# A change to a kernel

A Trainium2 kernel in raw Bass. Each change is traced through the code before it is run; then its result is given, and at the end why.

## The inputs

From the reference program:

~~~python
kernel_name = 'mk_conv_preact_d2_conv_nchw256_r4_79ef8e'
~~~

The reference program's inputs, by name, type and shape:

~~~text
x: float32 [8, 64, 16, 16]
L0_conv_Wq: float32 [64, 64]
L0_conv_Wk: float32 [64, 64]
L0_conv_Wv: float32 [64, 64]
L0_conv_off_w: float32 [144, 64, 3, 3]
L0_conv_off_b: float32 [144]
L0_conv_attn_w: float32 [72, 64, 3, 3]
L0_conv_attn_b: float32 [72]
L0_conv_Wo: float32 [64, 64]
L1_conv_p1_w: float32 [32, 64, 3, 3]
L1_conv_p1_b: float32 [32]
L1_conv_p2_w: float32 [32, 64, 3, 3]
L1_conv_p2_b: float32 [32]
L1_conv_p_w: float32 [64, 32, 3, 3]
L1_conv_p_gn_g: float32 [64]
L1_conv_p_gn_b: float32 [64]
L1_conv_c1_w: float32 [64, 64, 1, 1]
L1_conv_gn1_g: float32 [64]
L1_conv_gn1_b: float32 [64]
L1_conv_c2_w: float32 [64, 64, 3, 3]
L1_conv_c2_b: float32 [64]
~~~

## The kernel

This version passes the check below. Parts that the changes do not touch are left out, as marked.

~~~python
from contextlib import ExitStack
import numpy as np
import concourse.bass as bass
from concourse import mybir
ALU = mybir.AluOpType
ACT = mybir.ActivationFunctionType
F32 = mybir.dt.float32
F32R = mybir.dt.float32r
I32 = mybir.dt.int32
AX_X = mybir.AxisListType.X
N, C, H, W = 8, 64, 16, 16
HEADS, KS = 8, 3
K2 = KS * KS
HD = C // HEADS
CD = 32
P = 128
HALF = N // 2
DUO = 2
HW = H * W
PW = W + 2
NCH = 3 * K2 * HEADS
KHW = K2 * HEADS * W
EPS = 1e-5
LO_ROW = 32
STEP = 0.5 * (W - 1) * (2.0 / W)
CHUNKS = ((0, 2), (2, 4), (6, 4), (10, 4), (14, 2))
NC = len(CHUNKS)
XM = 4
CKM = K2 * XM * HEADS
CXM = XM * HEADS
CVM = XM * C
CONV_BANKS = ((1,), (0, 1), (0, 1), (0, 1), (0,))
WIN = 2
ND = 2 * WIN + 1
PADX = W - 1
VW = W + 2 * PADX
FULL = 2 * (W - 1) + 1
DX = [1, 2, 2, 2, 1]
ROWS = (2, 1, 3, 0, 4)
CELL0 = {2: 0, 1: 5, 3: 10, 0: 15, 4: 18}
CELLS = 21
GROUPS = ((0, 8, 2), (8, 15, 3), (15, 18, 4))
OWN_ROW = 4
APPLY = (4, 2, 1, 3, 0)
RANGES = ((0, 5), (5, 9), (9, PW))
BEFORE = (0, 1, 2, 0, 0)
BETWEEN = (3, 2, 2, 0, 0)
WARM_LOAD, WARM_START, WARM_CHUNK = 14, 18, (0, 0, 0, 16, 10)
WARM_IN = (5, 4, 0)
PARTS = 3
G0, G_IN, G_C1, G_P, NORMS = 0, 1, 3, 5, 7
C_GT = 0
C_GB = C_GT + 2 * P
C_GD = C_GB + P
C_RAMP = C_GD + P
C_ID = C_RAMP + 2 * W - 1
NCONST = C_ID + P
def shape_constants():
    c = np.zeros((P, NCONST), np.float32)
    i = np.arange(P)
    c[i, C_ID + i] = 1
    same_group = (i[:, None] % C) // 2 == (i[None, :] % C) // 2
    c[:, C_GB:C_GB + P] = 0.5 * (same_group & (i[:, None] // C == i[None, :] // C))
    c[:, C_GD:C_GD + P] = c[:, C_GB:C_GB + P] * np.where(i[:, None] == i[None, :], 1, -1)
    for half in range(2):
        c[:, C_GT + half * P:C_GT + (half + 1) * P] = 0.5 * (same_group & (i[:, None] // C == half))
    c[:, C_RAMP:C_RAMP + 2 * W - 1] = np.arange(1 - W, W)
    return c
def build(nc, x, consts, w_off, w_v, off_bias, w_o, w12, b12, wp, wc1, wc2, vecs, out):
    with ExitStack() as ctx:
        def sb(name, shape, dt=F32):
            return ctx.enter_context(nc.sbuf_tensor(name, shape, dt))
        def sem(name):
            return ctx.enter_context(nc.semaphore(name))
# ... lines 75 to 77 left out
        w12_s = sb("w12_s", [P, K2, C])
        wc1_s = sb("wc1_s", [P, C])
        wc2_s = sb("wc2_s", [P, K2, C])
        wp_s = sb("wp_s", [P, K2, 2, C])
        w_v_s = sb("w_v_s", [P, C])
        bias_s = sb("bias_s", [P, NCH])
        bias_r = sb("bias_r", [P, NCH], F32R)
        ones_r = sb("ones_r", [P, P], F32R)
        u = sb("u", [P, 3 * K2, W, HEADS])
        mod = sb("mod", [P, K2, W, HEADS])
        beyond = sb("beyond", [P, 2 * CKM])
        hat = sb("hat", [P, 2, ND, 2 * CKM])
        wy = sb("wy", [P, ND, CKM])
# ... lines 91 to 119 left out
        sq = sb("sq", [P, NORMS, N])
        ab = sb("ab", [P, NORMS, 4, N])
        half_pow = sb("half_pow", [P, N])
        x1 = sb("x1", [P, HALF, HW])
        neg_b = sb("neg_b", [P, 1])
        w_raw = prod[:, 0:K2 * NCH].rearrange("p (t q) -> p t q", q=NCH)
        with ExitStack() as conv_scope:
            def conv_sb(name, shape, dt=F32R):
                return conv_scope.enter_context(nc.sbuf_tensor(name, shape, dt))
            g_t = conv_sb("g_t", [C, PW, PW, N], F32)
            g_pair = conv_sb("g_pair", [P, PW, PW, N])
            g_cross = conv_sb("g_cross", [P, PW, PW, N])
            w_pair = conv_sb("w_pair", [P, 2 * KS, NCH])
            w_v_pair = conv_sb("w_v_pair", [P, C])
            w_v_cross = conv_sb("w_v_cross", [P, C])
            w_cross = conv_sb("w_cross", [P, K2, NCH])
        g1 = sb("g1", [P, HALF, PW, PW])
        keep = sb("keep", [C, DUO * HW])
        r12 = x_t[:, 0:HALF, :].rearrange("p (b r) q -> p b r q", b=2)
        maxima = x_t[:, HALF:N, :].rearrange("p (b r) q -> p b r q", b=2)
        pooled = sb("pooled", [P, 2, PW, PW])
        c_aff = x_b
        pre = comb_t[:, :, :].rearrange("p j q -> p (j q)").rearrange("p (n q) -> p n q", q=HW)
# ... lines 143 to 146 left out
        psum = ctx.enter_context(nc.psum_tensor("bank", [P, 8, 512], F32))
        bank = [psum[:, i, :] for i in range(8)]
# ... lines 149 to 154 left out
        ld_w12, ld_wp, ld_vec, ld_c = sem("ld_w12"), sem("ld_wp"), sem("ld_vec"), sem("ld_c")
        zeroed = sem("zeroed")
        bias_zero = sem("bias_zero")
        v_zero = sem("v_zero")
        w_high = sem("w_high")
        w_pair_ready = sem("w_pair_ready")
        w_split = sem("w_split")
        g_high = sem("g_high")
        g_low = sem("g_low")
        g_copied = sem("g_copied")
        step = sem("step")
        stats_in = sem("stats_in")
        stats_ps = sem("stats_ps")
        var_ready = sem("var_ready")
# ... lines 169 to 175 left out
        off_ps = sem("off_ps")
        u_ready = sem("u_ready")
# ... lines 178 to 222 left out
        v_dram = nc.dram_tensor("v_rows", [P + 2 * (H - 1) * N, W * C], F32, kind="Internal").ap()
# ... lines 224 to 226 left out
        lo, hi = slice(0, C), slice(C, P)
        def inner(tile, n0, n, part=slice(0, P)):
            return tile[part, n0:n0 + n, 1:H + 1, 1:W + 1]
        def rows_cols(ap):
            return ap.rearrange("p (y x) -> p y x", x=W)
        def pair_stats(s):
            b, q = {G_IN: (5, 0), G_IN + 1: (4, 0), G_C1: (2, HW), G_C1 + 1: (6, HW), G_P: (0, HW),
                    G_P + 1: (4, HW)}[s]
            return bank[b][:, q:q + 3 * DUO]
        def cell_blocks(c, g):
            q0, q1, _ = GROUPS[g]
            cols = (q1 - q0) * CHUNKS[c][1] * HEADS
            n = -(-cols // P)
            return n, cols // n, 2 * g, bank[(2, 3, 2)[g]]
        def cells_ps(c, i):
            cx = CHUNKS[c][1] * HEADS
            if CELL0[i] >= GROUPS[-1][0]:
                return bank[3][:, 2 * P:2 * P + 3 * cx]
            return cell_bank[:, CELL0[i] * cx:(CELL0[i] + 5) * cx]
        R12_BANK, C1_BANK, P_BANK, OUT_BANK = (0, 4), (2, 6), (0, 4), (2, 6)
        def pair_banks(b):
            return psum[:, b:b + 2, 0:HW]
        @block.sync
        def _(sp):
            sp.dma_start(x_b[lo, :, :], x_d[0:HALF].rearrange("n c p -> c n p")).then_inc(ld_x[0], 16)
            sp.dma_start(cst[:, 0:C_GB], consts[:, 0:C_GB]).then_inc(ld_gt, 16)
            sp.dma_start(w_raw[lo], w_off).then_inc(ld_w0[1], 16)
            sp.wait_ge(bias_zero, 1)
            for row in (0, LO_ROW):
                sp.dma_start(bias_s[row:row + 1, :], off_bias).then_inc(ld_w0[2], 16)
            for rows in (lo, hi):
                sp.dma_start(w_v_s[rows, :], w_v).then_inc(ld_w0[0], 16)
# ... lines 259 to 279 left out
            with sp.If(count > 0):
# ... lines 281 to 288 left out
                with sp.Fori(0, FULL) as k:
                    sp.wait_ge(far_row_done, k + 1)
                    sp.dma_start(vfar[:, PADX:PADX + W, :].rearrange("p x c -> p (x c)"),
                                 v_dram[bass.ds(k * N, P), :]).then_inc(far_v, 16)
            for n in range(0, HALF, 2):
                sp.wait_ge(res_ready, n + 1)
                for half, rows in enumerate((lo, hi)):
                    sp.dma_start(out_d[n, half], res[rows, n, :]).then_inc(stored, 16)
            sp.wait_ge(stored, 2 * 16 * HALF)
        @block.gpsimd
        def _(pool):
            nc.gpsimd.memset(ones[:, :], 1.0).then_inc(zeroed, 1)
            nc.gpsimd.memset(bias_s[:, :], 0.0).then_inc(bias_zero, 1)
            nc.gpsimd.memset(half_pow[:, :], -0.5)
            nc.gpsimd.memset(g_pair[:, PW - 1, :, :].bitcast(F32), 0.0)
            nc.gpsimd.memset(ones_r[:, :].bitcast(F32), 1.0)
            nc.gpsimd.memset(w_v_pair[:, :].bitcast(F32), 0.0)
            nc.gpsimd.memset(w_pair[:, 1::2, :].bitcast(F32), 0.0).then_inc(zeroed, 1)
            nc.gpsimd.memset(v[:, :, :, :], 0.0).then_inc(v_zero, 1)
            pool.wait_ge(zeroed, 2)
            nc.gpsimd.tensor_tensor(pow_out[:, :], ones[:, :], half_pow[:, 0:1], ALU.pow).then_inc(pow_warm, 1)
            def rstd(s, cols):
                pool.wait_ge(var_ready, s + 1)
                nc.gpsimd.tensor_tensor(ab[:, s, 2, 0:cols], ab[:, s, 1, 0:cols], half_pow[:, 0:cols],
                                        ALU.pow).then_inc(rstd_ready, 1)
            rstd(G0, N)
            pool.wait_ge(rstd_ready, 1)
            pool.wait_ge(w_high, 3)
            row = slice(LO_ROW, LO_ROW + 1)
            nc.gpsimd.tensor_tensor(bias_r[row, :], bias_s[row, :], bias_r[row, :].bitcast(F32),
                                    ALU.subtract).then_inc(w_split, 1)
            pool.wait_ge(w_split, 2)
            nc.gpsimd.memset(wp_s[:, :, :, :], 0.0).then_inc(wp_zero, 1)
            pool.wait_ge(off_ps, NC)
            nc.gpsimd.memset(keep[:, :], 1.0).then_inc(keep_ready, 1)
            pool.wait_ge(keep_ready, 1)
            nc.gpsimd.memset(keep[:, :].rearrange("p (r i) -> p r i", i=W)[:, :, W - 1:W], 0.0)
            for padded in (g1, pooled, g2):
                last = nc.gpsimd.memset(padded[:, :, :, :], 0.0)
            last.then_inc(borders, 1)
            for s in range(G_IN, NORMS):
                rstd(s, DUO)
        DVE_IMAGES = 6
        def image_parts(n):
            rows = (lo, hi)[n // HALF]
            return (g_t[:, 1:W + 1, 1:H + 1, n].rearrange("p x y -> p y x"), rows_cols(x_b[rows, n % HALF, :]),
                    ab[rows, G0, 2, n:n + 1], ab[rows, G0, 3, n:n + 1])
        @block.scalar
        def _(act):
            act.dma_start(x_b[hi, :, :], x_d[HALF:N].rearrange("n c p -> c n p")).then_inc(ld_x[1], 16)
            act.dma_start(w_raw[hi], w_off).then_inc(ld_w0[1], 16)
            act.wait_ge(zeroed, 1)
            nc.scalar.activation(warm[:, :], ones[:, :], ACT.Sigmoid)
            act.wait_ge(ld_w0[1], 32)
            act.wait_ge(zeroed, 2)
            nc.scalar.activation(w_pair[hi, 0::2, :], w_raw[hi, 1::KS, :], ACT.Copy).then_inc(w_high, 1)
            nc.scalar.activation(w_cross[:, :, :], w_raw, ACT.Copy).then_inc(w_high, 1)
            act.wait_ge(g_zero, 1)
            act.wait_ge(norm_ready, 1)
            for n in range(DVE_IMAGES, N):
                to, image, scale, shift = image_parts(n)
                nc.scalar.activation(to, image, ACT.Identity, bias=shift, scale=scale).then_inc(g_ready, 1)
            def copy_high(r):
                act.wait_ge(g_high, r + 1)
                xa, xb = RANGES[r]
                xl = max(xa, 1)
                nc.scalar.activation(g_pair[hi, xl - 1:xb - 1], g_pair[lo, xl:xb], ACT.Copy)
                nc.scalar.activation(g_cross[hi, xa:xb], g_pair[lo, xa:xb], ACT.Copy).then_inc(g_copied, 1)
            act.wait_ge(ld_w0[2], 32)
            nc.scalar.activation(bias_r[:, :], bias_s[:, :], ACT.Copy).then_inc(w_high, 1)
            copy_high(0)
            copy_high(1)
            def copy_values():
                act.wait_ge(v_zero, 1)
                act.wait_ge(v_ps, 1)
                for b in range(4):
                    last = nc.scalar.activation(v[:, WIN, WIN + 4 * b:WIN + 4 * (b + 1), :],
                                                bank[4 + b][:, :].rearrange("p (x q) -> p x q", q=P)[:, :, 0:C],
                                                ACT.Copy)
                last.then_inc(v_ready, 1)
            def copy_offsets(c):
                x0 = CHUNKS[c][0]
                act.wait_ge(off_ps, c + 1)
                if c == 0:
                    for j in range(2):
                        last = nc.scalar.activation(u[:, :, x0 + j, :],
                                                    bank[1 + j][:, j * NCH:(j + 1) * NCH].rearrange(
                                                        "p (k h) -> p k h", h=HEADS), ACT.Copy)
                for b, k in enumerate(CONV_BANKS[c] if c else ()):
                    xa = x0 + 2 * b
                    last = nc.scalar.activation(u[:, :, xa:xa + 2, :].rearrange("p k x h -> p x k h"),
                                                bank[k][:, 0:2 * NCH].rearrange("p (x k h) -> p x k h", x=2, h=HEADS),
                                                ACT.Copy)
                last.then_inc(u_ready, 1)
            def distances(c, d0, d1):
                x0, w = CHUNKS[c]
                ck = K2 * w * HEADS
                xs = slice(x0, x0 + w)
                act.wait_ge(u_ready, c + 1)
                if d0 == 0:
                    nc.scalar.activation(mod[:, :, xs, :], u[:, 2 * K2:, xs, :], ACT.Sigmoid).then_inc(mod_ready, 1)
                    if c >= 2:
                        act.wait_ge(hat_used, c - 1)
                for d in range(d0, d1):
                    nc.scalar.activation(
                        hat[:, c % 2, d, 0:2 * ck].rearrange("p (k x h) -> p k x h", x=w, h=HEADS),
                        u[:, 0:2 * K2, xs, :], ACT.Abs, bias=float(WIN - d), scale=STEP).then_inc(dist_done, 1)
            def hats(c):
                ck = K2 * CHUNKS[c][1] * HEADS
                act.wait_ge(dist_done, ND * (c + 1))
                nc.scalar.activation(beyond[:, 0:2 * ck], hat[:, c % 2, WIN, 0:2 * ck], ACT.Relu, bias=-float(WIN),
                                     accum_out=vfar_sum[:, c:c + 1]).then_inc(far_test, 1)
                act.wait_ge(far_test, c + 1)
                nc.scalar.activation(hat[:, c % 2, :, 0:2 * ck], hat[:, c % 2, :, 0:2 * ck], ACT.Relu, bias=1.0,
                                     scale=-1.0).then_inc(hat_ready, 1)
            def copy_sums(c, g):
                n, size, b0, bank_ps = cell_blocks(c, g)
                act.wait_ge(tap_ps, len(GROUPS) * c + g + 1)
                if c:
                    act.wait_ge(cell_ps, len(GROUPS) * (c - 1) + g + 1)
                nc.scalar.activation(cell_t[0:size, b0:b0 + n, :],
                                     bank_ps[0:size, 0:n * P].rearrange("p (b q) -> p b q", q=P),
                                     ACT.Copy).then_inc(cell_ts, 1)
            def evacuate(c):
                x0, w = CHUNKS[c]
                act.wait_ge(part_used, ND * (c + 1))
                nc.scalar.activation(comb_t[:, x0 // 2:(x0 + w) // 2, :],
                                     comb_bank[:, 0:w * C].rearrange("p (j q) -> p j q", q=P),
                                     ACT.Copy).then_inc(comb_ts, 1)
            copy_high(2)
            copy_offsets(0)
# ... lines 420 to 439 left out
            def branches(g):
                act.wait_ge(r12_ps, g + 1)
                both = pair_banks(R12_BANK[g])
                if g:
                    act.wait_ge(scanned, 1)
                nc.scalar.activation(r12[:, 1], both[hi], ACT.Relu, bias=b12_s[hi, 0:1]).then_inc(r12_ready, 1)
                if g:
                    act.wait_ge(scanned, 2)
                nc.scalar.activation(r12[:, 0].rearrange("p r (x y) -> p r y x", y=H),
                                     both[lo].rearrange("p r (y x) -> p r y x", x=W), ACT.Relu,
                                     bias=b12_s[lo, 0:1]).then_inc(r12_ready, 1)
            def affine_c(g):
                act.wait_ge(norm_ready, g + 2)
                for r in range(2):
                    last = nc.scalar.activation(c_aff[:, DUO * g + r, :], pair_banks(C1_BANK[g])[:, r],
                                                ACT.Identity, bias=ab[:, G_C1 + g, 3, r:r + 1],
                                                scale=ab[:, G_C1 + g, 2, r:r + 1])
                last.then_inc(caff_ready, 1)
            def second_input(g):
                n = DUO * g
                act.wait_ge(pre_ready, n + 1)
                nc.scalar.activation(inner(g2, n, 1)[:, 0], rows_cols(pre[:, n, :]), ACT.Relu,
                                     bias=ab[:, G_P + g, 3, 0:1]).then_inc(g2_ready, 1)
            act.wait_ge(ld_vec, 32)
            act.wait_ge(x1_ready, 1)
            nc.scalar.activation(x1_b, x1[:, :, :], ACT.Identity, bias=vec_s[:, 4:5]).then_inc(x1_b_ready, 1)
            branches(0)
# ... lines 467 to 471 left out
            for n in range(1, HALF, 2):
                act.wait_ge(res_ready, n + 1)
                for half, rows in enumerate((lo, hi)):
                    act.dma_start(out_d[n, half], res[rows, n, :]).then_inc(stored, 16)
        @block.vector
        def _(ve):
            steps = [0]
            def tick(ins):
                steps[0] += 1
                ins.then_inc(step, 1)
                return steps[0]
            def link(ins):
                ve.wait_ge(step, tick(ins))
            def norm_stats(s, views):
# ... lines 486 to 495 left out
                last.then_inc(stats_in, 1)
            def variance(s, cols, stat):
                ve.wait_ge(stats_ps, s + 1)
                link(nc.vector.tensor_copy(ab[:, s, 0:2, 0:cols], stat.rearrange("p (n t) -> p t n", t=2)))
                link(nc.vector.tensor_tensor(sq[:, s, 0:cols], ab[:, s, 0, 0:cols], ab[:, s, 0, 0:cols], ALU.mult))
                nc.vector.scalar_tensor_tensor(ab[:, s, 1, 0:cols], ab[:, s, 1, 0:cols], EPS, sq[:, s, 0:cols],
                                               ALU.add, ALU.subtract).then_inc(var_ready, 1)
            def pair_variance(s):
                ve.wait_ge(stats_ps, s + 1)
                means, apart = pair_stats(s)[:, 0:2 * DUO].rearrange("p (n t) -> p t n", t=2), pair_stats(s)[:, 2 * DUO:]
                link(nc.vector.tensor_copy(sq[:, s, 0:DUO], apart))
                link(nc.vector.tensor_tensor(sq[:, s, 0:DUO], apart, sq[:, s, 0:DUO], ALU.mult))
                nc.vector.scalar_tensor_tensor(ab[:, s, 1, 0:DUO], means[:, 1], EPS, sq[:, s, 0:DUO],
                                               ALU.add, ALU.add).then_inc(var_ready, 1)
                link(nc.vector.tensor_copy(ab[:, s, 0, 0:DUO], means[:, 0]))
            def affine(s, cols, gamma=None, beta=None, extra=None):
                ve.wait_ge(rstd_ready, s + 1)
                scale, shift = ab[:, s, 2, 0:cols], ab[:, s, 3, 0:cols]
                if gamma is not None:
                    link(nc.vector.tensor_scalar(scale, scale, gamma, None, ALU.mult))
                ins = nc.vector.scalar_tensor_tensor(shift, ab[:, s, 0, 0:cols], -1.0, scale, ALU.mult, ALU.mult)
                if beta is not None:
                    link(ins)
                    ins = nc.vector.tensor_scalar(shift, shift, beta, extra, ALU.add, ALU.add)
                ins.then_inc(norm_ready, 1)
            def far_displacements():
                def wait(n):
                    ve.wait_ge(far, n)
                def run(base, steps):
                    for j, ins in enumerate(steps):
                        ins().then_inc(far, 1)
                        wait(base + j + 1)
                    ve.sem_inc(far_runs, 1)
                    return base + len(steps)
# ... lines 530 to 532 left out
                def hat_steps(a, src, i):
                    t = fdist[:, a]
                    ramp = cst[:, bass.ds(C_RAMP + i, 1)]
                    return [lambda: nc.vector.tensor_copy(fmove[:, :], ramp),
                            lambda: nc.vector.tensor_scalar(t, src, STEP, fmove[:, 0:1], ALU.mult, ALU.subtract),
                            lambda: nc.vector.scalar_tensor_tensor(t, t, -1.0, t, ALU.mult, ALU.min),
                            lambda: nc.vector.tensor_scalar(t, t, 1.0, 0.0, ALU.add, ALU.max)]
                def row_steps(i):
                    return hat_steps(1, uy, i) + [
                        lambda: nc.vector.tensor_tensor(fdist[:, 1], fdist[:, 1], m, ALU.mult)]
                def cell_steps(i):
                    return hat_steps(0, ux, i) + [
                        lambda: nc.vector.tensor_tensor(fprod, fdist[:, 0], fdist[:, 1], ALU.mult),
                        lambda: nc.vector.tensor_reduce(fcell[:, :], fprod.rearrange("p k q -> p q k"),
                                                        AX_X, ALU.add),
                        lambda: nc.vector.tensor_tensor(
                            fpart.rearrange("p x (h e) -> p (x h) e", e=HD),
                            vfar[:, bass.ds(i, W), :].rearrange("p x (h e) -> p (x h) e", e=HD),
                            fcell[:, :].unsqueeze(2).to_broadcast([P, W * HEADS, HD]), ALU.mult),
                        lambda: nc.vector.tensor_tensor(far_sum, far_sum, fpart, ALU.add)]
                ROW, CELL = 5, 8
                per_row = ROW + FULL * CELL
                ve.wait_ge(part_used, ND * NC)
                first = run(0, [lambda: nc.vector.memset(vfar[:, :, :], 0.0),
                                lambda: nc.vector.memset(far_sum, 0.0)])
# ... lines 558 to 571 left out
                for par in range(2):
                    add_input(par, 0, CHUNKS[-1][0] // 2).then_inc(far_added, 1)
                ve.wait_ge(far_added, 2)
            def add_input(par, j0, j1):
                def columns(t):
                    return t[:, :, :].rearrange("p n (y j a) -> p a j y n", a=2, j=W // 2)[:, par, j0:j1]
                return nc.vector.tensor_tensor(columns(x1), y0_banks[par][:, :].rearrange(
                    "p (j y n) -> p j y n", y=H, n=HALF)[:, j0:j1], columns(x_b), ALU.add)
            def residual(c):
                x0, w = CHUNKS[c]
                ve.wait_ge(y0_ps, c + 1)
                for par in range(2):
                    last = add_input(par, x0 // 2, (x0 + w) // 2)
                return last
            nc.vector.memset(g_t[:, :, :, :], 0.0).then_inc(g_zero, 1)
            for half in range(2):
                ve.wait_ge(ld_x[half], 16)
            norm_stats(G0, [x_b[:, n, :] for n in range(HALF)])
            variance(G0, N, bank[7][:, 0:2 * N])
            ve.wait_ge(ld_w0[1], 32)
            ve.wait_ge(zeroed, 2)
            for kx, single in ((0, 0), (2, 1)):
                nc.vector.tensor_copy(w_pair[lo, single::2, :], w_raw[lo, kx::KS, :]).then_inc(w_pair_ready, 1)
            affine(G0, N)
            ve.wait_ge(norm_ready, 1)
            ve.wait_ge(g_zero, 1)
            for n in range(DVE_IMAGES):
                to, image, scale, shift = image_parts(n)
                nc.vector.tensor_scalar(to, image, scale, shift, ALU.mult, ALU.add).then_inc(g_ready, 1)
            ve.wait_ge(g_ready, N)
            for r, (xa, xb) in enumerate(RANGES):
                nc.vector.tensor_copy(g_pair[lo, xa:xb], g_t[:, xa:xb]).then_inc(g_high, 1)
                ve.wait_ge(g_high, r + 1)
                nc.vector.tensor_tensor(g_cross[lo, xa:xb], g_t[:, xa:xb], g_pair[lo, xa:xb].bitcast(F32),
                                        ALU.subtract).then_inc(g_low, 1)
                if r == 0:
                    ve.wait_ge(w_high, 2)
                    nc.vector.tensor_tensor(w_cross[hi, :, :], w_raw[hi], w_cross[hi, :, :].bitcast(F32),
                                            ALU.subtract).then_inc(w_split, 1)
            ve.wait_ge(ld_w0[0], 32)
            nc.vector.tensor_copy(w_v_pair[lo, :], w_v_s[lo, :])
            link(nc.vector.tensor_copy(w_v_cross[:, :], w_v_s[:, :]))
            nc.vector.tensor_tensor(w_v_cross[hi, :], w_v_s[hi, :], w_v_cross[hi, :].bitcast(F32),
                                    ALU.subtract).then_inc(w_pair_ready, 1)
            applied = [0]
            def chunk(c):
# ... lines 618 to 621 left out
                def product(i):
                    nd, d0, q0 = 2 * DX[i] + 1, WIN - DX[i], CELL0[i]
                    return nc.vector.tensor_tensor(
                        prod[:, 0:K2 * CELLS * cx].rearrange("p (k q s) -> p q k s", k=K2, s=cx)[:, q0:q0 + nd],
                        hat[:, c % 2, d0:d0 + nd, 0:ck].rearrange("p d (k s) -> p d k s", s=cx),
                        wy[:, i:i + 1, 0:ck].rearrange("p d (k s) -> p d k s", s=cx).to_broadcast([P, nd, K2, cx]),
                        ALU.mult)
                def apply(i):
# ... lines 630 to 642 left out
                    else:
                        last_group = CELL0[i] >= GROUPS[-1][0]
                        ve.wait_ge(cell_ps, len(GROUPS) * c + (3 if last_group else 2))
                        weights = cells_ps(c, i).rearrange("p (d q) -> p d q", d=nd)
                    xa = x0 + WIN - DX[i]
# ... lines 648 to 685 left out
            def window_test():
                ve.wait_ge(far_test, NC)
                nc.vector.tensor_scalar(vflag[:, 0, :], vmin[:, :], 0.0, None, ALU.is_le)
                nc.vector.tensor_scalar(vflag[:, 1, :], vfar_sum[:, :], 0.0, None, ALU.is_gt).then_inc(flag_in, 1)
# ... lines 690 to 695 left out
            with ve.If(count > 0):
                far_displacements()
            residual(NC - 1).then_inc(x1_ready, 1)
            def x1_stats(g):
                norm_stats(G_IN + g, [x1[:, DUO * g + j, :] for j in range(DUO)])
            def first_input(g):
                s = G_IN + g
                ve.wait_ge(rstd_ready, s + 1)
                for j in range(DUO):
                    n = DUO * g + j
                    nc.vector.tensor_scalar(inner(g1, n, 1)[:, 0], rows_cols(x1[:, n, :]), ab[:, s, 0, j:j + 1],
                                            ab[:, s, 2, j:j + 1], ALU.subtract, ALU.mult).then_inc(g1_ready, 1)
            ve.wait_ge(x1_ready, 1)
            x1_stats(0)
# ... lines 710 to 717 left out
            def c1_stats(g):
                ve.wait_ge(c_ps, g + 1)
                norm_stats(G_C1 + g, [pair_banks(C1_BANK[g])[:, r] for r in range(2)])
            def reverse(ap):
                n = ap.ap[-1][1]
                return bass.AP(ap.tensor, ap.offset + n - 1, [ap.ap[0], [-1, n]])
            def pools(g):
                for k, b in enumerate((1, 0)):
                    ve.wait_ge(r12_ready, 2 * g + k + 1)
                    nc.vector.tensor_tensor_scan(reverse(maxima[:, b].rearrange("p r q -> p (r q)")),
                                                 reverse(keep[:, :]),
                                                 reverse(r12[:, b].rearrange("p r q -> p (r q)")), 0.0,
                                                 ALU.mult, ALU.max).then_inc(scanned, 1)
                ve.wait_ge(scanned, 2 * (g + 1))
                for r, rows in enumerate((lo, hi)):
                    nc.vector.tensor_tensor(pooled[rows, g, 1:H + 1, 1:W + 1],
                                            maxima[:, 0, r].rearrange("p (x y) -> p y x", y=H),
                                            rows_cols(maxima[:, 1, r]), ALU.add).then_inc(pooled_ready, 1)
            def p_stats(g):
                ve.wait_ge(p_ps, g + 1)
                norm_stats(G_P + g, [pair_banks(P_BANK[g])[:, r] for r in range(2)])
            def c1_affine(g):
                affine(G_C1 + g, DUO, vec_s[:, 2:3], vec_s[:, 3:4], vec_s[:, 1:2])
            def both_branches(g):
# ... lines 742 to 751 left out
                nc.vector.tensor_scalar(inner(g2, n, 1)[:, 0], rows_cols(pre[:, n, :]), ab[:, s, 3, 1:2], 0.0,
                                        ALU.add, ALU.max).then_inc(g2_half, 1)
            def results(g):
                ve.wait_ge(o_ps, g + 1)
                for k in range(DUO):
                    n = DUO * g + k
                    nc.vector.scalar_tensor_tensor(res[:, n, :], pair_banks(OUT_BANK[g])[:, k], neg_b[:, 0:1],
                                                   x1_b[:, n, :], ALU.max, ALU.add).then_inc(res_ready, 1)
            c1_stats(0)
            pools(0)
# ... lines 762 to 778 left out
        def _(pe):
            ident = cst[:, C_ID:C_ID + P]
            def group_means(s, cols, out_ap, mats):
                pe.wait_ge(stats_in, s + 1)
                for i, m in enumerate(mats):
                    last = nc.tensor.matmul(out_ap[:, 2 * cols * i:2 * cols * (i + 1)], cst[:, m:m + P],
                                            mv[:, s, 0:cols, :].rearrange("p n t -> p (n t)"), start=True, stop=True)
                last.then_inc(stats_ps, 1)
            def group_mean(s):
                pe.wait_ge(stats_in, s + 1)
                stat = pair_stats(s)
                nc.tensor.matmul(stat[:, 0:2 * DUO], cst[:, C_GB:C_GB + P],
                                 mv[:, s, 0:DUO, :].rearrange("p n t -> p (n t)"), start=True, stop=True)
                nc.tensor.matmul(stat[:, 2 * DUO:], cst[:, C_GD:C_GD + P], mv[:, s, 0:DUO, 0], start=True,
                                 stop=True).then_inc(stats_ps, 1)
            def keep_warm(n, ps):
                for _ in range(n):
                    nc.tensor.matmul(ps.rearrange("p (a q) -> p a q", q=P), ones_r[:, :],
                                     ones_r[:, :].unsqueeze(1).to_broadcast([P, 4, P]), start=True, stop=True)
            pe.wait_ge(zeroed, 2)
            keep_warm(WARM_LOAD, bank[0][:, :])
            pe.wait_ge(ld_gt, 16)
            group_means(G0, HALF, bank[7], (C_GT, C_GT + P))
            keep_warm(WARM_START, bank[0][:, :])
            def values():
                pe.wait_ge(w_pair_ready, 3)
                for ready in (g_low, g_copied):
                    pe.wait_ge(ready, len(RANGES))
                for x in range(W):
                    for src, w in ((g_pair, w_v_pair), (g_cross, w_v_cross)):
                        last = nc.tensor.matmul(bank[4 + x // 4][:, (x % 4) * P:(x % 4 + 1) * P].rearrange(
                            "p (a c) -> p a c", c=C), src[:, x + 1, 1:H + 1, :].rearrange("p y n -> p (y n)"),
                            w[:, :].unsqueeze(1).to_broadcast([P, 2, C]), start=(src is g_pair),
                            stop=(src is g_cross))
                last.then_inc(v_ps, 1)
            def column_ps(c, j):
                if c == 0:
                    return bank[1 + j][:, j * NCH:(j + 1) * NCH]
                return bank[CONV_BANKS[c][j // 2]][:, (j % 2) * NCH:(j % 2 + 1) * NCH]
            def pair_taps(c, j):
                x = CHUNKS[c][0] + j
                if j == 0:
                    last_column = min(sum(CHUNKS[c]) + 2, PW - 1)
                    ranges = 1 + sum(xb <= last_column for _, xb in RANGES)
                    for ready in (g_low, g_copied):
                        pe.wait_ge(ready, ranges)
                if c and j == (2 if c == 1 else 0):
                    pe.wait_ge(u_ready, c)
                for t in range(2 * KS):
                    ky, single = t // 2, t % 2
                    nc.tensor.matmul(column_ps(c, j), g_pair[:, x + 2 * single, ky:ky + H, :].rearrange("p y n -> p (y n)"),
                                     w_pair[:, t, :], start=(t == 0), stop=False)
            def cross_taps(c, j):
                x = CHUNKS[c][0] + j
                for t in range(K2):
                    ky, kx = t // KS, t % KS
                    nc.tensor.matmul(column_ps(c, j), g_cross[:, x + kx, ky:ky + H, :].rearrange("p y n -> p (y n)"),
                                     w_cross[:, t, :], start=False, stop=False)
                last = nc.tensor.matmul(column_ps(c, j), ones_r[:, :], bias_r[:, :], start=False, stop=True)
                if j == CHUNKS[c][1] - 1:
                    last.then_inc(off_ps, 1)
            def conv_column(c, j):
                pair_taps(c, j)
                cross_taps(c, j)
            def tap_sum(c, g):
                q0, _, rows = GROUPS[g]
                n, size, _, out_ps = cell_blocks(c, g)
                cx = CHUNKS[c][1] * HEADS
                pe.wait_ge(prod_ready, (len(ROWS) - 1) * c + rows)
                for b in range(n):
                    for t in range(K2):
                        at = (t * CELLS + q0) * cx + b * size
                        last = nc.tensor.matmul(out_ps[0:size, b * P:(b + 1) * P], prod[:, at:at + size], ident,
                                                start=(b == 0 and t == 0), stop=(b == n - 1 and t == K2 - 1),
                                                is_transpose=True)
                last.then_inc(tap_ps, 1)
            def cells_back(c, g):
                q0, q1, _ = GROUPS[g]
                n, size, b0, _ = cell_blocks(c, g)
                cx = CHUNKS[c][1] * HEADS
                pe.wait_ge(cell_ts, len(GROUPS) * c + g + 1)
                out_ps = cells_ps(c, 0) if g == len(GROUPS) - 1 else cell_bank[:, q0 * cx:q1 * cx]
                for b in range(n):
                    last = nc.tensor.transpose(out_ps[:, b * size:(b + 1) * size], cell_t[0:size, b0 + b, :],
                                               cst[0:size, C_ID:C_ID + size])
                last.then_inc(cell_ps, 1)
# ... lines 865 to 876 left out
            def project(out_banks, src, j0, j1, done):
                for par in range(2):
                    rows = slice(par * C, (par + 1) * C)
                    for half in range(2):
                        last = nc.tensor.matmul(
                            out_banks[par][half * C:(half + 1) * C, j0 * C:j1 * C], w_o_s[rows, :],
                            src[rows, j0:j1, :].rearrange("p j (y n) -> p j y n", n=N)[
                                :, :, :, half * HALF:(half + 1) * HALF], start=True, stop=True)
                last.then_inc(done, 1)
            def y0(c):
                x0, w = CHUNKS[c]
                pe.wait_ge(comb_ts, c + 1)
                project(y0_banks, comb_t, x0 // 2, (x0 + w) // 2, y0_ps)
            pe.wait_ge(w_high, 2)
            pe.wait_ge(w_pair_ready, 2)
            pe.wait_ge(ld_cst, 16)
            for j in range(CHUNKS[0][1]):
                pair_taps(0, j)
            pe.wait_ge(w_high, 3)
            pe.wait_ge(w_split, 2)
            for j in range(CHUNKS[0][1]):
                cross_taps(0, j)
            conv_column(1, 0)
            conv_column(1, 1)
            values()
            conv_column(1, 2)
            conv_column(1, 3)
            pe.wait_ge(v_ready, 1)
            pe.wait_ge(ld_w0[3], 16)
            pending = [(c, j) for c in range(2, NC) for j in range(CHUNKS[c][1])]
            for c in range(NC):
                for k in range(BEFORE[c]):
                    conv_column(*pending.pop(0))
                if WARM_CHUNK[c]:
                    pe.wait_ge(u_ready, NC)
                    keep_warm(WARM_CHUNK[c], bank[0][:, :])
                tap_sum(c, 0)
                tap_sum(c, 1)
                cells_back(c, 0)
                tap_sum(c, 2)
                cells_back(c, 1)
                cells_back(c, 2)
                if c:
                    y0(c - 1)
                if c == NC - 1:
                    pe.wait_ge(flag_in, 1)
                    nc.tensor.matmul(bank[1][0:1, 0:2 * NC], ones[:, :],
                                     vflag[:, :, :].rearrange("p a c -> p (a c)"), start=True,
                                     stop=True).then_inc(flag_ps, 1)
                for m in range(ND):
                    if m < BETWEEN[c]:
                        conv_column(*pending.pop(0))
                    if c == NC - 1 and m == ND - 1:
                        pe.wait_ge(flag_sb, 1)
                        count = pe.value_load(vcount[0:1, 0:1], min_val=0, max_val=2 * NC * P)
                    row_sum(c, m)
            y0(NC - 1)
            with pe.If(count > 0):
                pe.wait_ge(far_ts, 1)
# ... lines 936 to 945 left out
            keep_warm(WARM_IN[2], bank[0][:, :])
            def image(ap):
                return ap.rearrange("p (y x) -> p y x", x=W)
            def window(tile, rows, n, t):
                ky, kx = t // KS, t % KS
                return tile[rows, n, ky:ky + H, kx:kx + W]
# ... lines 952 to 964 left out
            def skip_conv(g):
                for r, rows in enumerate((lo, hi)):
                    for k in range(2):
                        last = nc.tensor.matmul(image(bank[C1_BANK[g] + r][k * C:(k + 1) * C, 0:HW]), wc1_s[rows, :],
                                                window(g1, rows, DUO * g + k, K2 // 2), start=True, stop=True)
                last.then_inc(c_ps, 1)
# ... lines 971 to 1004 left out
_LAYOUT = ("x", "consts", "w_off", "w_v", "off_bias", "w_o", "w12", "b12", "wp", "wc1", "wc2", "vecs")
def kernel(**inputs):
# ... lines 1007 to 1013 left out
    def by_tap(off, attn):
        off = off.reshape((HEADS, K2, 2) + off.shape[1:])
        attn = attn.reshape((1, HEADS, K2) + attn.shape[1:])
        both = _np.concatenate([_np.moveaxis(off, 2, 0), attn])
        return _np.swapaxes(both, 1, 2).reshape((NCH,) + attn.shape[3:])
# ... lines 1019 to 1033 left out
    for name in _LAYOUT:
        t = _np.ascontiguousarray(arrays[name])
        feed[f"in_{name}"] = t
        args.append(nc.dram_tensor(f"in_{name}", t.shape, _mybir.dt.from_np(t.dtype), kind="ExternalInput").ap())
    args.append(nc.dram_tensor("out_0", (N, C, H, W), F32, kind="ExternalOutput").ap())
# ... lines 1039 to 1041 left out
~~~

## The check

Each version is built for the chip and then run in the instruction-level simulator with its race detector on. The run must end, and the outputs must be finite and agree with the reference within bounds. A version can fail by a data race, a semaphore race, a deadlock, NaN or inf, wrong values, a read of memory that it has not written, or a refusal by the build. The simulator fills memory that was never written with NaN and refuses most reads of bytes that still belong to an earlier tile.

## Change 1, to the kernel above

~~~diff
--- before.py
+++ after.py
@@ -29,7 +29,7 @@
 CKM = K2 * XM * HEADS
 CXM = XM * HEADS
 CVM = XM * C
-CONV_BANKS = ((1,), (0, 1), (0, 1), (0, 1), (0,))
+PAIRS = W // 2
 WIN = 2
 ND = 2 * WIN + 1
 PADX = W - 1
@@ -42,7 +42,7 @@
 GROUPS = ((0, 8, 2), (8, 15, 3), (15, 18, 4))
 OWN_ROW = 4
 APPLY = (4, 2, 1, 3, 0)
-RANGES = ((0, 5), (5, 9), (9, PW))
+RANGES = ((1, 4), (4, 8), (8, W + 1))
 BEFORE = (0, 1, 2, 0, 0)
 BETWEEN = (3, 2, 2, 0, 0)
 WARM_LOAD, WARM_START, WARM_CHUNK = 14, 18, (0, 0, 0, 16, 10)
@@ -81,7 +81,7 @@
         wp_s = sb("wp_s", [P, K2, 2, C])
         w_v_s = sb("w_v_s", [P, C])
         bias_s = sb("bias_s", [P, NCH])
-        bias_r = sb("bias_r", [P, NCH], F32R)
+        bias_r = sb("bias_r", [P, 2, NCH], F32R)
         ones_r = sb("ones_r", [P, P], F32R)
         u = sb("u", [P, 3 * K2, W, HEADS])
         mod = sb("mod", [P, K2, W, HEADS])
@@ -123,13 +123,14 @@
         x1 = sb("x1", [P, HALF, HW])
         neg_b = sb("neg_b", [P, 1])
         w_raw = prod[:, 0:K2 * NCH].rearrange("p (t q) -> p t q", q=NCH)
+        w_taps = w_raw.rearrange("p (y x) q -> p y (x q)", x=KS)
         with ExitStack() as conv_scope:
             def conv_sb(name, shape, dt=F32R):
                 return conv_scope.enter_context(nc.sbuf_tensor(name, shape, dt))
             g_t = conv_sb("g_t", [C, PW, PW, N], F32)
             g_pair = conv_sb("g_pair", [P, PW, PW, N])
             g_cross = conv_sb("g_cross", [P, PW, PW, N])
-            w_pair = conv_sb("w_pair", [P, 2 * KS, NCH])
+            w_pair = conv_sb("w_pair", [P, 2, KS * NCH])
             w_v_pair = conv_sb("w_v_pair", [P, C])
             w_v_cross = conv_sb("w_v_cross", [P, C])
             w_cross = conv_sb("w_cross", [P, K2, NCH])
@@ -159,6 +160,7 @@
         w_high = sem("w_high")
         w_pair_ready = sem("w_pair_ready")
         w_split = sem("w_split")
+        bias_split = sem("bias_split")
         g_high = sem("g_high")
         g_low = sem("g_low")
         g_copied = sem("g_copied")
@@ -233,6 +235,8 @@
             b, q = {G_IN: (5, 0), G_IN + 1: (4, 0), G_C1: (2, HW), G_C1 + 1: (6, HW), G_P: (0, HW),
                     G_P + 1: (4, HW)}[s]
             return bank[b][:, q:q + 3 * DUO]
+        def pair_ps(j, s0, s1):
+            return bank[j % 2][:, s0 * NCH:s1 * NCH]
         def cell_blocks(c, g):
             q0, q1, _ = GROUPS[g]
             cols = (q1 - q0) * CHUNKS[c][1] * HEADS
@@ -300,10 +304,10 @@
             nc.gpsimd.memset(ones[:, :], 1.0).then_inc(zeroed, 1)
             nc.gpsimd.memset(bias_s[:, :], 0.0).then_inc(bias_zero, 1)
             nc.gpsimd.memset(half_pow[:, :], -0.5)
-            nc.gpsimd.memset(g_pair[:, PW - 1, :, :].bitcast(F32), 0.0)
             nc.gpsimd.memset(ones_r[:, :].bitcast(F32), 1.0)
             nc.gpsimd.memset(w_v_pair[:, :].bitcast(F32), 0.0)
-            nc.gpsimd.memset(w_pair[:, 1::2, :].bitcast(F32), 0.0).then_inc(zeroed, 1)
+            nc.gpsimd.memset(g_pair[:, :, PW - 1, :].bitcast(F32), 0.0)
+            nc.gpsimd.memset(w_pair[:, 1, :].bitcast(F32), 0.0).then_inc(zeroed, 1)
             nc.gpsimd.memset(v[:, :, :, :], 0.0).then_inc(v_zero, 1)
             pool.wait_ge(zeroed, 2)
             nc.gpsimd.tensor_tensor(pow_out[:, :], ones[:, :], half_pow[:, 0:1], ALU.pow).then_inc(pow_warm, 1)
@@ -315,11 +319,12 @@
             pool.wait_ge(rstd_ready, 1)
             pool.wait_ge(w_high, 3)
             row = slice(LO_ROW, LO_ROW + 1)
-            nc.gpsimd.tensor_tensor(bias_r[row, :], bias_s[row, :], bias_r[row, :].bitcast(F32),
-                                    ALU.subtract).then_inc(w_split, 1)
-            pool.wait_ge(w_split, 2)
+            nc.gpsimd.tensor_tensor(bias_r[row, :, :], bias_s[row, :].unsqueeze(1).to_broadcast([1, 2, NCH]),
+                                    bias_r[row, :, :].bitcast(F32), ALU.subtract).then_inc(bias_split, 1)
+            pool.wait_ge(bias_split, 1)
+            pool.wait_ge(w_split, 1)
             nc.gpsimd.memset(wp_s[:, :, :, :], 0.0).then_inc(wp_zero, 1)
-            pool.wait_ge(off_ps, NC)
+            pool.wait_ge(off_ps, PAIRS)
             nc.gpsimd.memset(keep[:, :], 1.0).then_inc(keep_ready, 1)
             pool.wait_ge(keep_ready, 1)
             nc.gpsimd.memset(keep[:, :].rearrange("p (r i) -> p r i", i=W)[:, :, W - 1:W], 0.0)
@@ -340,8 +345,7 @@
             act.wait_ge(zeroed, 1)
             nc.scalar.activation(warm[:, :], ones[:, :], ACT.Sigmoid)
             act.wait_ge(ld_w0[1], 32)
-            act.wait_ge(zeroed, 2)
-            nc.scalar.activation(w_pair[hi, 0::2, :], w_raw[hi, 1::KS, :], ACT.Copy).then_inc(w_high, 1)
+            nc.scalar.activation(w_pair[hi, 0, :], w_taps[hi, 1, :], ACT.Copy).then_inc(w_high, 1)
             nc.scalar.activation(w_cross[:, :, :], w_raw, ACT.Copy).then_inc(w_high, 1)
             act.wait_ge(g_zero, 1)
             act.wait_ge(norm_ready, 1)
@@ -351,11 +355,11 @@
             def copy_high(r):
                 act.wait_ge(g_high, r + 1)
                 xa, xb = RANGES[r]
-                xl = max(xa, 1)
-                nc.scalar.activation(g_pair[hi, xl - 1:xb - 1], g_pair[lo, xl:xb], ACT.Copy)
+                nc.scalar.activation(g_pair[hi, xa:xb, 0:PW - 1], g_pair[lo, xa:xb, 1:PW], ACT.Copy)
                 nc.scalar.activation(g_cross[hi, xa:xb], g_pair[lo, xa:xb], ACT.Copy).then_inc(g_copied, 1)
             act.wait_ge(ld_w0[2], 32)
-            nc.scalar.activation(bias_r[:, :], bias_s[:, :], ACT.Copy).then_inc(w_high, 1)
+            nc.scalar.activation(bias_r[:, :, :], bias_s[:, :].unsqueeze(1).to_broadcast([P, 2, NCH]),
+                                 ACT.Copy).then_inc(w_high, 1)
             copy_high(0)
             copy_high(1)
             def copy_values():
@@ -367,24 +371,19 @@
                                                 ACT.Copy)
                 last.then_inc(v_ready, 1)
             def copy_offsets(c):
-                x0 = CHUNKS[c][0]
-                act.wait_ge(off_ps, c + 1)
-                if c == 0:
-                    for j in range(2):
-                        last = nc.scalar.activation(u[:, :, x0 + j, :],
-                                                    bank[1 + j][:, j * NCH:(j + 1) * NCH].rearrange(
-                                                        "p (k h) -> p k h", h=HEADS), ACT.Copy)
-                for b, k in enumerate(CONV_BANKS[c] if c else ()):
-                    xa = x0 + 2 * b
-                    last = nc.scalar.activation(u[:, :, xa:xa + 2, :].rearrange("p k x h -> p x k h"),
-                                                bank[k][:, 0:2 * NCH].rearrange("p (x k h) -> p x k h", x=2, h=HEADS),
-                                                ACT.Copy)
-                last.then_inc(u_ready, 1)
+                x0, w = CHUNKS[c]
+                for j in range(x0 // 2, (x0 + w) // 2):
+                    act.wait_ge(off_ps, j + 1)
+                    ps = pair_ps(j, 0, 2)
+                    nc.scalar.activation(u[:, :, 2 * j:2 * j + 2, :].rearrange("p k x h -> p x k h"),
+                                         bass.AP(ps.tensor, ps.offset + NCH,
+                                                 [ps.ap[0], [-NCH, 2], [HEADS, 3 * K2], [1, HEADS]]),
+                                         ACT.Copy).then_inc(u_ready, 1)
             def distances(c, d0, d1):
                 x0, w = CHUNKS[c]
                 ck = K2 * w * HEADS
                 xs = slice(x0, x0 + w)
-                act.wait_ge(u_ready, c + 1)
+                act.wait_ge(u_ready, (x0 + w) // 2)
                 if d0 == 0:
                     nc.scalar.activation(mod[:, :, xs, :], u[:, 2 * K2:, xs, :], ACT.Sigmoid).then_inc(mod_ready, 1)
                     if c >= 2:
@@ -590,8 +589,7 @@
             variance(G0, N, bank[7][:, 0:2 * N])
             ve.wait_ge(ld_w0[1], 32)
             ve.wait_ge(zeroed, 2)
-            for kx, single in ((0, 0), (2, 1)):
-                nc.vector.tensor_copy(w_pair[lo, single::2, :], w_raw[lo, kx::KS, :]).then_inc(w_pair_ready, 1)
+            nc.vector.tensor_copy(w_pair[lo, :, :], w_taps[lo, 0::2, :]).then_inc(w_pair_ready, 1)
             affine(G0, N)
             ve.wait_ge(norm_ready, 1)
             ve.wait_ge(g_zero, 1)
@@ -801,7 +799,7 @@
             group_means(G0, HALF, bank[7], (C_GT, C_GT + P))
             keep_warm(WARM_START, bank[0][:, :])
             def values():
-                pe.wait_ge(w_pair_ready, 3)
+                pe.wait_ge(w_pair_ready, 2)
                 for ready in (g_low, g_copied):
                     pe.wait_ge(ready, len(RANGES))
                 for x in range(W):
@@ -811,35 +809,41 @@
                             w[:, :].unsqueeze(1).to_broadcast([P, 2, C]), start=(src is g_pair),
                             stop=(src is g_cross))
                 last.then_inc(v_ps, 1)
-            def column_ps(c, j):
-                if c == 0:
-                    return bank[1 + j][:, j * NCH:(j + 1) * NCH]
-                return bank[CONV_BANKS[c][j // 2]][:, (j % 2) * NCH:(j % 2 + 1) * NCH]
-            def pair_taps(c, j):
-                x = CHUNKS[c][0] + j
-                if j == 0:
-                    last_column = min(sum(CHUNKS[c]) + 2, PW - 1)
-                    ranges = 1 + sum(xb <= last_column for _, xb in RANGES)
-                    for ready in (g_low, g_copied):
-                        pe.wait_ge(ready, ranges)
-                if c and j == (2 if c == 1 else 0):
-                    pe.wait_ge(u_ready, c)
-                for t in range(2 * KS):
-                    ky, single = t // 2, t % 2
-                    nc.tensor.matmul(column_ps(c, j), g_pair[:, x + 2 * single, ky:ky + H, :].rearrange("p y n -> p (y n)"),
-                                     w_pair[:, t, :], start=(t == 0), stop=False)
-            def cross_taps(c, j):
-                x = CHUNKS[c][0] + j
-                for t in range(K2):
-                    ky, kx = t // KS, t % KS
-                    nc.tensor.matmul(column_ps(c, j), g_cross[:, x + kx, ky:ky + H, :].rearrange("p y n -> p (y n)"),
-                                     w_cross[:, t, :], start=False, stop=False)
-                last = nc.tensor.matmul(column_ps(c, j), ones_r[:, :], bias_r[:, :], start=False, stop=True)
-                if j == CHUNKS[c][1] - 1:
+            def column(j, x):
+                s0, s1 = max(2 * j - x, 0), min(2 * j + 3 - x, 2)
+                kx = x - 2 * j + s0
+                return pair_ps(j, s0, s1), slice(kx * NCH, (kx + s1 - s0) * NCH)
+            def open_pair(j):
+                last = min(2 * j + 2, W - 1)
+                for ready in (g_low, g_copied):
+                    pe.wait_ge(ready, 1 + sum(xb <= last + 1 for _, xb in RANGES))
+                if j >= 2:
+                    pe.wait_ge(u_ready, j - 1)
+                nc.tensor.matmul(pair_ps(j, 0, 2), ones_r[:, :], bias_r[:, :, :].rearrange("p s q -> p (s q)"),
+                                 start=True, stop=False)
+            def high_taps(j, x):
+                ps, cols = column(j, x)
+                nc.tensor.matmul(ps, g_pair[:, x + 1, 0:H, :].rearrange("p y n -> p (y n)"), w_pair[:, 0, cols],
+                                 start=False, stop=False)
+                nc.tensor.matmul(ps, g_pair[:, x + 1, 2:2 + H, :].rearrange("p y n -> p (y n)"), w_pair[:, 1, cols],
+                                 start=False, stop=False)
+            def cross_taps(j, x):
+                ps, cols = column(j, x)
+                w = w_cross[:, :, :].rearrange("p (y x) q -> p y (x q)", x=KS)
+                for ky in range(KS):
+                    last = nc.tensor.matmul(ps, g_cross[:, x + 1, ky:ky + H, :].rearrange("p y n -> p (y n)"),
+                                            w[:, ky, cols], start=False,
+                                            stop=(x == min(2 * j + 2, W - 1) and ky == KS - 1))
+                return last
+            def conv_half(j, half):
+                if half == 0:
+                    open_pair(j)
+                for x in (2 * j - 1 + 2 * half, 2 * j + 2 * half):
+                    if 0 <= x < W:
+                        high_taps(j, x)
+                        last = cross_taps(j, x)
+                if half == 1:
                     last.then_inc(off_ps, 1)
-            def conv_column(c, j):
-                pair_taps(c, j)
-                cross_taps(c, j)
             def tap_sum(c, g):
                 q0, _, rows = GROUPS[g]
                 n, size, _, out_ps = cell_blocks(c, g)
@@ -887,28 +891,30 @@
                 x0, w = CHUNKS[c]
                 pe.wait_ge(comb_ts, c + 1)
                 project(y0_banks, comb_t, x0 // 2, (x0 + w) // 2, y0_ps)
-            pe.wait_ge(w_high, 2)
-            pe.wait_ge(w_pair_ready, 2)
+            pe.wait_ge(w_high, 3)
+            pe.wait_ge(w_pair_ready, 1)
             pe.wait_ge(ld_cst, 16)
-            for j in range(CHUNKS[0][1]):
-                pair_taps(0, j)
-            pe.wait_ge(w_high, 3)
-            pe.wait_ge(w_split, 2)
-            for j in range(CHUNKS[0][1]):
-                cross_taps(0, j)
-            conv_column(1, 0)
-            conv_column(1, 1)
+            pe.wait_ge(bias_split, 1)
+            open_pair(0)
+            for x in range(KS):
+                high_taps(0, x)
+            pe.wait_ge(w_split, 1)
+            for x in range(KS):
+                last = cross_taps(0, x)
+            last.then_inc(off_ps, 1)
+            for half in range(2):
+                conv_half(1, half)
             values()
-            conv_column(1, 2)
-            conv_column(1, 3)
+            for half in range(2):
+                conv_half(2, half)
             pe.wait_ge(v_ready, 1)
             pe.wait_ge(ld_w0[3], 16)
-            pending = [(c, j) for c in range(2, NC) for j in range(CHUNKS[c][1])]
+            pending = [(j, half) for j in range(3, PAIRS) for half in range(2)]
             for c in range(NC):
                 for k in range(BEFORE[c]):
-                    conv_column(*pending.pop(0))
+                    conv_half(*pending.pop(0))
                 if WARM_CHUNK[c]:
-                    pe.wait_ge(u_ready, NC)
+                    pe.wait_ge(u_ready, PAIRS)
                     keep_warm(WARM_CHUNK[c], bank[0][:, :])
                 tap_sum(c, 0)
                 tap_sum(c, 1)
@@ -925,7 +931,7 @@
                                      stop=True).then_inc(flag_ps, 1)
                 for m in range(ND):
                     if m < BETWEEN[c]:
-                        conv_column(*pending.pop(0))
+                        conv_half(*pending.pop(0))
                     if c == NC - 1 and m == ND - 1:
                         pe.wait_ge(flag_sb, 1)
                         count = pe.value_load(vcount[0:1, 0:1], min_val=0, max_val=2 * NC * P)
~~~

### Trace

1. The hunks in order:
   - `CONV_BANKS` goes and `PAIRS` = 8 comes. `RANGES` becomes (1,4), (4,8), (8,17).
   - `bias_r` becomes [P,2,216] F32R. `w_taps` is a view of `w_raw`. `w_pair` becomes [P,2,648].
   - Semaphore `bias_split` and helper `pair_ps` (banks 0 and 1) are new.
   - Pool: the memsets of `g_pair` and `w_pair` change, the bias split counts on `bias_split`, and the waits become `w_split` 1 and `off_ps` 8.
   - ACT: one `zeroed` wait goes. The copies of `w_pair`, `g_pair[hi]` and `bias_r` change. `copy_offsets` works per pair, and `distances` has a new `u_ready` count.
   - DVE: one `w_pair` copy replaces two.
   - PE: `values` waits for 2. `column`, `open_pair`, `high_taps`, `cross_taps` and `conv_half` replace the column code. The opening sequence, `pending` and the warm wait follow.

2. Weights. `w_raw` is indexed by t = 3·ky + kx, so `w_taps[:, ky]` is 648 contiguous values for kx = 0..2. Rows lo of `w_pair` get ky = 0 and 2 from `w_taps[lo, 0::2, :]`, shape [64,2,648] on both sides. Rows hi of slot 0 get ky = 1, and rows hi of slot 1 stay zero from the memset. Does the removed ACT wait on `zeroed` 2 expose a write overlap? The memset now covers `w_pair[:, 1, :]` and ACT writes `w_pair[hi, 0, :]`, which are different bytes. DVE writes slot 1 of lo after its own `ve.wait_ge(zeroed, 2)`. The other ACT reads have their own order: `bias_s` through `bias_zero`, the DMA and `ld_w0[2]`.

3. Activations. `g_pair[hi, x, y]` = `g_pair[lo, x, y+1]` for y = 0..16, and y = 17 is zeroed by Pool. `high_taps` reads rows 0:16 with slot 0: lo gives ky = 0, hi gives ky = 1. It reads rows 2:18 with slot 1: lo gives ky = 2, and hi meets zero weights on finite data. The last read row, 17 on hi, is the memset row. That memset precedes the `w_pair` memset on Pool's FIFO, whose increment brings `zeroed` to 2, and PE waits for 2. DVE overwrites row 17 of lo after the same wait; ACT never writes row 17 of hi.

4. Columns 0 and 17 of `g_pair` and `g_cross` now get no copy. Is either read? Every read uses `x + 1` with x in 0..15, so padded columns 1..16, and `RANGES` covers exactly 1..16. `values` also uses `x + 1`. Nothing reads the unwritten columns.

5. `open_pair` range waits. j = 0: last padded column 3, count 1, and range 0 ends at 3. j = 1: column 5, count 2. j = 2: column 7, count 2, and range 1 ends at 7. j = 3: column 9, count 3. j = 7: `last` = 15, column 16, 1 + (4, 8) = 3. Each count covers its reads, and it never exceeds the three increments.

6. Output slots. `column(j, x)` puts output column 2j in slot 1 and 2j+1 in slot 0.
   - x = 2j−1: s0 = 1, s1 = 2, kx = 0, right for column 2j.
   - x = 2j: both slots, kx 0 and 1, right for columns 2j+1 and 2j.
   - x = 2j+1: kx 1 and 2.
   - x = 2j+2: slot 0 only, kx = 2.

   At j = 0, x = −1 is skipped (`range(KS)` is 0..2); at j = 7, half 1 keeps x = 15 only. The skipped columns are zero padding. `copy_offsets` starts at `ps.offset + NCH` with step −NCH, so it reads slot 1 and then slot 0 into columns 2j and 2j+1. The pattern stays inside the 432 columns.

7. Accumulation. The bias matmul writes 432 fp32 columns with `start=True`, below the 512 of one bank. The Trainium skill's PSUM page says this clears the bank's bits and sets those of the written columns; all later taps use `start=False`, so they add. Does slot 1 suffer because the final `stop` reaches slot 0 only for j < 7? The same page says that on hardware `last_mm` has no observable effect and a synchronised partial read is allowed. A pair split over two halves can stay open across `row_sum`; the visible `tap_sum` banks are 2 and 3. Lines defining `cell_bank` and `comb_bank`, and `row_sum`, are left out; banks 0 and 1 already held conv columns at these same places.

8. Bias. ACT copies `bias_s` to both halves of `bias_r`, Pool replaces row 32 with the remainder after `w_high` 3, and PE waits for `w_high` 3 and `bias_split` 1 before `open_pair(0)`. The Pool operand shapes are [1,2,216], all in SBUF. `w_split` now has one increment, by DVE, and the visible waits ask for 1. Reads of `w_cross` follow that wait.

9. Bank reuse. Pair j waits `u_ready` ≥ j−1, which is the count after pair j−2 left the same bank. Pair 2 waits 1, pair 5 waits 4, pair 7 waits 6. ACT reads one bank while PE writes the other. `keep_warm` into bank 0 at c = 3 waits `u_ready` 8, and the flag matmul in bank 1 follows it.

10. Can this order deadlock? `pending` has ten halves, matching `BEFORE` + `BETWEEN` = 3 + 7. Half 3a stands where column (2,0) stood, and so on to 7b. Each pair needs at most the preceding chunk's `copy_offsets`: pair 3 needs pair 1's copy, pair 5 needs pair 3's, pair 7 needs pair 5's. These are no stronger than the old per-chunk waits. The last half of each chunk stands at the old place of its last column, so `off_ps` arrives no later in PE order. The new early waits (`w_high` 3, `bias_split`) depend on G0 statistics, which PE issues earlier, and on ACT, DVE and Pool work that does not await PE again.

11. Remaining counts. `distances` waits 1, 3, 5, 7, 8, the pairs through each chunk. `w_pair_ready` totals 2 and `values` waits 2. Pool waits `off_ps` 8 before reusing conv memory; all PE conv reads and `values` precede that increment. `bias_r` grows by 864 bytes; the SBUF total cannot be formed. Unseen lines in `chunk` and the ACT schedule could wait on `u_ready`; no printed line shows a stale count.

12. Weighing: no fault was found. The riskiest new access is the reversed PSUM read in `copy_offsets`; `act.wait_ge(off_ps, j + 1)` orders it, and `kx = x - 2 * j + s0` makes its order right. The next riskiest is bank reuse, closed by `pe.wait_ge(u_ready, j - 1)`. The forecast is a pass, with the residual risk in unseen waits and space.

Verdict before the run: it passes the check (chance of passing: 87 in 100).

### Result

The version passed the check. It also gave the right result on a Trainium2 chip.

## Why change 1 passed

A near version failed with a data race:

~~~text
RaceCondition: Serialization hazard (Pool instruction with Q7 core 4 writing SBUF partitions 64-79 then Pool instruction with Q7 core 0 writing SBUF partitions 64-79): the earlier instruction is Pool instruction #9 and engine Pool is only synchronized with Pool instructions through #4 when the current instruction issues; two Q7 cores both reading, or both writing, the same 16 SBUF partitions at the same time can corrupt data and hang the Pool engine (seen on trn2 hardware). Make the Pool engine wait for the earlier instruction's completion before it issues the current one.
Earlier instruction:
I-131 :  PL Memset out=[dt.float32@w_v_pair_set:[[64, 128], [1, 64]]] mode=Const constant=0 
[cut]
~~~

From that version to this one:

~~~diff
--- before.py
+++ after.py
@@ -307,6 +307,6 @@
             nc.gpsimd.memset(ones_r[:, :].bitcast(F32), 1.0)
             nc.gpsimd.memset(w_v_pair[:, :].bitcast(F32), 0.0)
-            nc.gpsimd.memset(g_pair[hi, :, PW - 1, :].bitcast(F32), 0.0)
-            nc.gpsimd.memset(w_pair[hi, 1, :].bitcast(F32), 0.0).then_inc(zeroed, 1)
+            nc.gpsimd.memset(g_pair[:, :, PW - 1, :].bitcast(F32), 0.0)
+            nc.gpsimd.memset(w_pair[:, 1, :].bitcast(F32), 0.0).then_inc(zeroed, 1)
             nc.gpsimd.memset(v[:, :, :, :], 0.0).then_inc(v_zero, 1)
             pool.wait_ge(zeroed, 2)
~~~

The weak place is the run of Pool memsets between `nc.gpsimd.memset(ones[:, :], 1.0)` and `pool.wait_ge(zeroed, 2)`, where no wait separates one instruction from the next. In a Pool compute instruction the Q7 cores are counted from the operand's start partition, as the message shows, and the skill's GPSIMD page says consecutive Pool instructions are no barrier between cores.

In this version `g_pair[:, :, PW - 1, :]` and `w_pair[:, 1, :]` start at partition 0, like `w_v_pair[:, :]` before them and `v` after. Core 4 therefore holds partitions 64-79 in every one, and each core runs its own share in order.

The near version used `g_pair[hi, :, PW - 1, :]` and `w_pair[hi, 1, :]`, which start at 64. There core 0 writes 64-79 while core 4 may still be writing them for the memset of `w_v_pair`, the earlier instruction (I-131) in the message. The later one is cut; it is likely the `g_pair[hi, ...]` memset, next in the code.

The wider memsets write extra lo bytes. That is harmless, since `ve.wait_ge(zeroed, 2)` precedes the DVE writes there.

The bias subtraction starts at partition 32 and is fenced by `pool.wait_ge(rstd_ready, 1)` before and `pool.wait_ge(bias_split, 1)` after.

The trace in hindsight. The forecast was right. Steps 5, 6, 9 and 10 carried it: range counts, slot order, bank reuse and queue order all recount as written. The trace left one risk untested: step 2 compared the `w_pair` memset with ACT writes by bytes and with DVE writes by a wait, and step 3 used Pool's FIFO, but neither asked at which partition each memset starts. Step 8 checked the bias operands' shapes without naming the waits that fence an instruction starting at partition 32. Steps 7 and 11 rested partly on left-out lines (`cell_bank`, `row_sum`, `chunk`). The pass settles those doubts and the space doubt for this version.

To carry over. When Pool memsets are edited in a run without waits, compare their start partitions, not only those of neighbours: a slice starting at 64 after a full-height one puts another Q7 core on the same 16 partitions and needs a completion wait or an explicit drain between them.
